# A change to a kernel

A Trainium2 kernel in raw Bass. Each change is traced through the code before it is run; then its result is given, and at the end why.

## The inputs

From the reference program:

~~~python
kernel_name = 'mk_conv_preact_d2_conv_nhwc64_r2_83c83b'
~~~

The reference program's inputs, by name, type and shape:

~~~text
x: float32 [32, 64, 32, 32]
L0_conv_qkv_w: float32 [64, 192]
L0_conv_qkv_b: float32 [192]
L0_conv_proj_w: float32 [64, 64]
L0_conv_proj_b: float32 [64]
L0_conv_meta_w1: float32 [2, 128]
L0_conv_meta_b1: float32 [128]
L0_conv_meta_w2: float32 [128, 4]
L0_conv_meta_b2: float32 [4]
L0_conv_tau: float32 [4]
L0_conv_ln1_g: float32 [64]
L0_conv_ln1_b: float32 [64]
L0_conv_ln2_g: float32 [64]
L0_conv_ln2_b: float32 [64]
L0_conv_ffn_w1: float32 [64, 256]
L0_conv_ffn_b1: float32 [256]
L0_conv_ffn_w2: float32 [256, 64]
L0_conv_ffn_b2: float32 [64]
L1_conv_conv_w: float32 [16, 64]
L1_conv_W1: float32 [448, 448]
L1_conv_b1: float32 [448]
L1_conv_W2: float32 [448, 448]
L1_conv_b2: float32 [448]
L1_conv_out_w: float32 [64, 7]
~~~

## The kernel

This version passes the check below. Parts that the changes do not touch are left out, as marked.

~~~python
from contextlib import ExitStack
import numpy as np
import concourse.bass as bass
from concourse import mybir
F32 = mybir.dt.float32
U32 = mybir.dt.uint32
ALU = mybir.AluOpType
ACT = mybir.ActivationFunctionType
X = mybir.AxisListType.X
B, C, H, W = 32, 64, 32, 32
PAIRS = B // 2
PIX = H * W
WS, SHIFT, HEADS = 8, 4, 4
DH = C // HEADS
TOK = WS * WS
# ... lines 16 to 19 left out
FFN = 4 * C
# ... lines 21 to 27 left out
TOP = 6
OC = C // 10 + 1
INDIM = TOP * C + TOK
MT = INDIM // 4
OUTDIM = TOK * OC
def after(eng, sem, count, limit=None):
    if isinstance(count, int):
        if limit is not None:
            count = min(count, limit)
        if count <= 0:
            return
    eng.wait_ge(sem, count)
def there(index, limit):
    return not isinstance(index, int) or 0 <= index < limit
def build(nc, x, qkv_w, proj_w, meta_w1, meta_b1, meta_w2, meta_b2, ffn_w1, ffn_b1, ffn_w2,
          conv_w, mlp_w1, mlp_b1, mlp_w2, mlp_b2, out_w, c_vecs, c_consts, c_rel, c_mask, c_iota,
          rec_dram, bias_dram, out):
    with ExitStack() as whole:
# ... lines 46 to 51 left out
        xs = sb(whole, "xs", [128, PAIRS, PIX])
# ... lines 53 to 56 left out
        ones = sum_image[:, C - DH:C + DH]
# ... lines 58 to 64 left out
        xu = xs[:, :, :].rearrange("c p (j n) -> c (p j) n", j=2)
        def gather_pieces(j):
            for wi in range(2):
                r = 16 * j + WS * wi + SHIFT
                rows = [(r, 0, WS)] if r + WS <= H else [(r, 0, H - r), (0, H - r, WS)]
                for r0, t0, t1 in rows:
# ... lines 71 to 77 left out
        def group_norm(stage, raw, dst, arrived, rstd_ps):
# ... lines 79 to 85 left out
            mean_rows = mean_group[:, C - DH:C + DH]
            def sum_rows(eng, bank, src):
                for e in range(2):
                    for g in range(4):
                        at = 128 * (2 * g + e)
                        last = eng.matmul(bank[32 * g:32 * (g + 1), 0:128], mean_rows, src[:, at:at + 128],
                                          start=(e == 0), stop=(e == 1))
                return last
            def fold(eng, dst, bank):
                return eng.tensor_reduce(dst, bank[:, 0:128].rearrange("c (h w) -> c w h", w=W), X, ALU.add)
            def place(eng, p, j, factors):
                for pc in gather_pieces(j):
                    img, win = piece(raw[:, p % RING], dst[:, 2 * p + j], *pc)
# ... lines 99 to 163 left out
        fw2_in, fw2 = (sb(whole, n, [128, 2, C]) for n in ("fw2_in", "fw2"))
# ... lines 165 to 168 left out
        wqk = sb(attention, "wqk", [128, 2, C])
        wq, wk = (wqk[:, n] for n in range(2))
        wv = sb(attention, "wv", [128, 128])
        wp = sb(attention, "wp", [128, C])
        bp = sb(attention, "bp", [128, 1])
        spread_keys = sb(attention, "spread_keys", [128, 2, 128])
        bias_q = sb(attention, "bias_q", [128, HEADS, TOK])
        mask = sb(attention, "mask", [128, 2, 2, TOK])
        bias_tab = sb(attention, "bias_tab", [128, 2, 2, 4, 2, TOK])
        vd = [sb(attention, f"vd{k}", [128, 2 * WIN, 2, 2, 2 * DH]) for k in range(2)]
        with ExitStack() as stage:
# ... lines 180 to 195 left out
            pw = sb(stage, "pw", [128, C])
# ... lines 197 to 216 left out
            for lo, hi in HALVES:
                loads += [(wqk[lo:hi], qkv_w[:, 0:2 * C].rearrange("c (t n) -> c t n", t=2)),
                          (wv[lo:hi, lo:hi], qkv_w[:, 2 * C:3 * C]), (pw[lo:hi, :], proj_w)]
# ... lines 220 to 228 left out
            def bias_scalar(act):
# ... lines 230 to 235 left out
                for qx in range(WS):
                    first = WS - 1 - qx
                    last = act.activation(by_dy[:, :, qx], by_dist[:, :, first:first + WS], ACT.Copy)
                last.then_inc(by_dy_ready, 1)
            def bias_spread(act):
                act.wait_ge(by_dy_ready, 1)
                for qy in range(WS):
                    first = WS - 1 - qy
                    last = act.activation(bias_rows[:, qy].rearrange("h x v u -> h v x u"),
                                          by_dy[:, first:first + WS], ACT.Copy)
# ... lines 246 to 249 left out
            def bias_load(act):
                act.wait_ge(bias_out, 16)
                for lo, hi in HALVES:
                    act.dma_start(bias_q[lo:hi], bias_dram.rearrange("h (q k) -> q h k", k=TOK)).then_inc(bias_in, 16)
            def bias_table(pool):
                pool.wait_ge(bias_in, 32)
                weights_there(pool)
                for j in range(2):
                    for hp in range(2):
                        for i in range(2):
                            shape = [128, 2, 2, TOK]
                            pool.tensor_tensor(bias_tab[:, j, hp, 2 * i:2 * i + 2],
                                               bias_q[:, 2 * hp:2 * hp + 2].unsqueeze(1).broadcast_to(shape),
                                               mask[:, j * i].unsqueeze(2).broadcast_to(shape), ALU.add)
# ... lines 264 to 273 left out
            with nc.Block() as block:
                @block.sync
                def _(sp):
                    sp.dma_start(consts[:, :], c_consts).then_inc(consts_in, 16)
                    for p in range(PAIRS):
                        after(sp, n1["first_half"], p - RING + 1)
                        after(sp, n1["second_half"], p - RING + 1)
                        for a, (lo, hi) in enumerate(HALVES):
                            sp.dma_start(raw[lo:hi, p % RING], x_pairs[a, :, p]).then_inc(x_in[p % RING], 16)
                @block.scalar
                def _(act):
                    act.preload_act_table_set(EXP_LN)
                    for dst, src in meta_loads:
                        act.dma_start(dst, src).then_inc(meta_in, 16)
# ... lines 288 to 292 left out
                def _(pool):
                    pool.memset(wv[:, :], 0.0).then_inc(zeroed, 1)
                    pool.wait_ge(zeroed, 1)
                    for dst, src in loads:
                        pool.dma_start(dst, src).then_inc(w_in, 16)
# ... lines 298 to 301 left out
                def _(dve):
# ... lines 303 to 310 left out
                    link(dve.tensor_scalar(mean_image, sum_image, 1.0 / C, None, ALU.mult))
                    link(dve.tensor_scalar(mean_group[:, :], sum_image, 1.0 / (C * H), None, ALU.mult))
                    def prepare(dve):
# ... lines 314 to 319 left out
                        link(dve.tensor_reduce(small[:, 0:1], pw[:, :], X, ALU.add))
                        link(dve.tensor_scalar(small[:, 1:2], small[:, 0:1], -1.0 / C, None, ALU.mult))
                        link(dve.tensor_scalar(wp[:, :], pw[:, :], small[:, 1:2], None, ALU.add))
# ... lines 323 to 325 left out
                        link(dve.tensor_tensor(bp[:, 0:1], bp[:, 0:1], bp_ps[:, 1:2], ALU.add))
# ... lines 327 to 337 left out
        with ExitStack() as stage:
            s = {k: sem(stage, k) for k in (
                "k_ps", "q_ps", "k_out", "q_out", "k_sq", "q_sq", "norm_ps", "norm_ln", "rnorm", "first_spread",
                "second_spread", "keys_even", "keys_odd", "queries", "v_ps", "v_out", "scores", "biased", "row_max",
                "shifted", "turned", "exped", "mixed", "sum_ln", "sum_recip", "heads", "proj_ps", "proj_out", "csq",
# ... lines 343 to 347 left out
            rv = sb(stage, "rv", [C, COLS])
# ... lines 349 to 351 left out
            sc = [sb(stage, f"sc{k}", [128, 4, 2, TOK]) for k in range(KEPT)]
            mx = [sb(stage, f"mx{k}", [128, 8]) for k in range(KEPT)]
            ob = [[sb(stage, f"ob{k}{a}", [128, COLS]) for a in range(2)] for k in range(2)]
            s_ps = [ps(stage, f"s_ps{k}", [128, 4, 2, TOK]) for k in range(2)]
# ... lines 356 to 359 left out
            mean_rows = mean_image[:, C - DH:C + DH]
            forward_zero = sem(stage, "forward_zero")
            def rows(n):
                return slice(32 * n, 32 * (n + 1))
# ... lines 364 to 378 left out
            def values(pe, p):
                if there(p, PAIRS):
                    pe.wait_ge(s["k_out"], 2 * p + 2)
                    for j in range(2):
                        for n in range(4):
                            cols = slice(128 * n, 128 * (n + 1))
                            last = pe.matmul(a_ps[j][:, cols], xu[:, 2 * p + j, cols], wv[:, :], start=True, stop=True)
                    last.then_inc(s["v_ps"], 1)
            def norms(pe, p):
                if there(p, PAIRS):
# ... lines 389 to 392 left out
                    for n, sq in enumerate((k_sq[0], k_sq[1], q_sq[0], q_sq[1])):
                        last = pe.matmul(n_ps[rows(n), :], sum_heads, sq[:, :], start=True, stop=True)
                    last.then_inc(s["norm_ps"], 1)
            def spread_first(pe, p):
                if there(p, PAIRS):
# ... lines 398 to 401 left out
                    for a in range(2):
                        pe.matmul(a_ps[a][:, :], spread_keys[rows(a), 0], rn[rows(a), :], start=True, stop=True)
                    for a in range(2):
                        last = pe.matmul(b_ps[a][:, :], spread_all[rows(2 + a)], rn[rows(2 + a), :], start=True, stop=True)
                    last.then_inc(s["first_spread"], 1)
            def spread_second(pe, p):
                if there(p, PAIRS):
                    pe.wait_ge(s["keys_even"], 2 * p + 2)
                    after(pe, s["proj_out"], 2 * (p - 2) + 2)
                    for a in range(2):
                        last = pe.matmul(a_ps[a][:, :], spread_keys[rows(a), 1], rn[rows(a), :], start=True, stop=True)
                    last.then_inc(s["second_spread"], 1)
            def score(pe, p, q):
                if there(p, PAIRS):
# ... lines 416 to 419 left out
                    for i, m, w in WINDOWS:
                        at = slice(TOK * (4 * i + 2 * m + w), TOK * (4 * i + 2 * m + w + 1))
                        for j in range(2):
                            row = rows(2 * j + hp)
                            last = pe.matmul(s_ps[j][TOK * w:TOK * (w + 1), 2 * i + m], qu[p % 2][a][row, at],
# ... lines 425 to 434 left out
            def mix(pe, p, a):
                if there(p, PAIRS):
                    pe.wait_ge(s["exped"], 8 * p + 4 * a + 4)
                    if a == 0:
                        if there(p + 1, PAIRS):
                            pe.wait_ge(s["queries"], 2 * (p + 1) + 2)
                        else:
                            pe.wait_ge(s["normed"], 2 * (p - 2) + 2)
                    else:
                        pe.wait_ge(s["heads"], 2 * p + 1)
                        if there(p + 2, PAIRS):
                            pe.wait_ge(s["q_out"], 2 * (p + 2) + 2)
                    for i, m, w in WINDOWS:
                        at = 4 * i + 2 * m + w
                        for j in range(2):
                            for hp in range(2):
                                pe.matmul(b_ps[0][rows(2 * j + hp), TOK * at:TOK * (at + 1)], vd[p % 2][:, WIN * j + at, a, hp],
                                          pt[a][2 * hp + j][:, 2 * i + m, TOK * w:TOK * (w + 1)], start=True, stop=True)
                    for j in range(2):
                        for hp in range(2):
                            last = pe.matmul(b_ps[1][rows(2 * j + hp), :], ones, pt[a][2 * hp + j][:, :, :],
                                             start=True, stop=True)
                    last.then_inc(s["mixed"], 1)
# ... lines 458 to 470 left out
            def variances(pe, p):
                if there(p, PAIRS):
# ... lines 473 to 477 left out
                    for j in range(2):
                        last = pe.matmul(n_ps[rows(j), :], mean_rows, csq[j][:, :], start=True, stop=True)
                    last.then_inc(s["var_ps"], 1)
            def spread_rstd(pe, p):
                if there(p, PAIRS):
# ... lines 483 to 487 left out
                    for j in range(2):
                        last = pe.matmul(b_ps[j][:, :], spread_image[rows(j)], rv[rows(j), :], start=True, stop=True)
# ... lines 490 to 509 left out
            def spread_values(act, p, j):
                if there(p, PAIRS):
                    act.wait_ge(s["v_ps"], p + 1)
                    after(act, s["mixed"], 2 * (p - 2) + 2)
# ... lines 514 to 519 left out
            def exponent(act, p, b):
                if there(p, PAIRS):
                    a, hp, j = b // 4, b // 2 % 2, b % 2
                    act.wait_ge(s["turned"], 8 * p + b + 1)
                    after(act, s["mixed"], 2 * (p - 1) + a + 1)
                    act.activation(pt[a][2 * hp + j][:, :, :], t_ps[:, :, :], ACT.Exp).then_inc(s["exped"], 1)
            def sum_recip(act, p, a):
                if there(p, PAIRS):
                    act.wait_ge(s["mixed"], 2 * p + a + 1)
# ... lines 529 to 537 left out
            def by_rows(act, p, j):
                if there(p, PAIRS):
                    act.wait_ge(s["skipped"], 2 * p + j + 1)
                    for i in range(2):
                        half = slice(TOK * 4 * i, TOK * 4 * (i + 1))
                        last = act.activation(xu[:, 2 * p + j, half].rearrange("c (y m x) -> c y m x", y=WS, m=4),
                                              cc[j][:, half].rearrange("c (m y x) -> c y m x", m=4, y=WS), ACT.Copy)
                    last.then_inc(s["unrolled"], 1)
            def var_log(act, p):
                if there(p, PAIRS):
                    act.wait_ge(s["var_ps"], p + 1)
                    after(act, s["rstd_ps"], p)
                    act.activation(rv[:, :], n_ps[0:C, :], ACT.Ln, bias=eps[0:C, 0:1]).then_inc(s["var_ln"], 1)
# ... lines 551 to 554 left out
            def bias_max(dve, p, b):
                if there(p, PAIRS):
# ... lines 557 to 559 left out
                    dve.tensor_tensor(sc[n % KEPT][:, :, :, :], s_ps[j][:, :, :, :], bias_tab[:, j, hp], ALU.add)\
# ... lines 561 to 585 left out
            def square(pool, p, a, src, dst, arrived, done):
                if there(p, PAIRS):
                    pool.wait_ge(s[arrived], 2 * p + a + 1)
                    after(pool, s["norm_ps"], p)
                    pool.tensor_tensor(dst[a][:, :], src[a][:, :], src[a][:, :], ALU.mult).then_inc(s[done], 1)
# ... lines 591 to 595 left out
            def shift(pool, p, b):
                if there(p, PAIRS):
# ... lines 598 to 600 left out
                    pool.tensor_tensor(v, v, mx[n % KEPT][:, :].unsqueeze(2).broadcast_to([128, 8, TOK]), ALU.subtract)\
                        .then_inc(s["shifted"], 1)
            def skip(pool, p, j):
                if there(p, PAIRS):
                    pool.wait_ge(s["normed"], 2 * p + j + 1)
                    pool.tensor_tensor(cc[j][:, :], xu[:, 2 * p + j], cc[j][:, :], ALU.add).then_inc(s["skipped"], 1)
            STEPS = range(PAIRS + 4)
            def tensor_step(pe, n):
# ... lines 609 to 614 left out
                mix(pe, n - 2, 0)
# ... lines 616 to 622 left out
                mix(pe, n - 2, 1)
# ... lines 624 to 692 left out
            with nc.Block() as block:
# ... lines 694 to 707 left out
                def _(sp):
                    sp.wait_ge(forward_zero, 1)
                    for dst, src in forward_loads:
                        sp.dma_start(dst, src).then_inc(forward_in, 16)
# ... lines 712 to 722 left out
        with ExitStack() as stage:
# ... lines 724 to 744 left out
            mean_rows = mean_image[:, C - DH:C + DH]
            group_rows = mean_group[:, C - DH:C + DH]
            def rows(n):
                return slice(32 * n, 32 * (n + 1))
            def hidden(pe, i, k, half):
                u = 4 * i + k
                if there(u, UNITS):
                    after(pe, s["gelu"], 4 * (u - 1) + 2 * half + 2)
                    for a, (lo, hi) in enumerate(HALVES):
                        last = pe.matmul(h_ps[2 * half + a][:, :], fw1[lo:hi, a, half], xu[lo:hi, u], start=True, stop=True)
# ... lines 755 to 766 left out
            def variances(pe, b):
                if there(b, SETS):
                    pe.wait_ge(s["csq"], 4 * b + 4)
                    after(pe, s["sqsum"], 2 * (b - 2) + 1)
                    for k in range(4):
                        last = pe.matmul(n_ps[rows(k), :], mean_rows, csq[:, k], start=True, stop=True)
                    last.then_inc(s["var_ps"], 1)
            def spread_rstd(pe, b, half):
                if there(b, SETS):
                    pe.wait_ge(s["rstd"], b + 1)
                    after(pe, s["scaled"], 4 * b + 2 * half)
                    for k in range(2):
                        r = rows(2 * half + k)
                        last = pe.matmul(r_ps[k][:, :], spread_image[r], rv[r, :], start=True, stop=True)
                    last.then_inc(s["rstd_ps"], 1)
            def sum_rows(pe, src):
                for e in range(2):
                    for g in range(4):
                        at = 128 * (2 * g + e)
                        last = pe.matmul(n_ps[rows(g), 0:128], group_rows, src[:, at:at + 128], start=(e == 0), stop=(e == 1))
# ... lines 787 to 839 left out
            def square_output(dve, i, k):
                u = 4 * i + k
                if there(u, UNITS):
                    dve.wait_ge(s["out"], u + 1)
                    after(dve, s["var_ps"], u // 4)
                    dve.scalar_tensor_tensor(csq[:, k], c_ps[:, :], fb2[:, 0:1], cc[:, u % 8], ALU.add, ALU.mult)\
# ... lines 846 to 852 left out
            def update(dve, b, k):
                u = 4 * b + k
                if there(u, UNITS):
                    dve.wait_ge(s["scaled"], u + 1)
                    dve.scalar_tensor_tensor(cc[:, u % 8], cc[:, u % 8], b12[:, 0:1], xu[:, u], ALU.add, ALU.add)\
# ... lines 858 to 862 left out
            def place(dve, b, k):
                u = 4 * b + k
                if there(u, UNITS):
# ... lines 866 to 870 left out
                    for r0, c0, t0, t1, w0, w1 in unroll_pieces(j):
                        dst, src = (t.rearrange("c (h w) -> c h w", w=W)[:, r0:r0 + t1 - t0, c0:c0 + w1 - w0]
                                    for t in (x1[:, p], xr[:, p % 2]))
                        last = dve.tensor_tensor(dst, src, rolled[:, t0:t1, w0:w1], ALU.add)
                    last.then_inc(s["placed"], 1)
            def fold(dve, dst):
                return dve.tensor_reduce(dst, n_ps[:, 0:128].rearrange("c (h w) -> c w h", w=W), X, ALU.add)
# ... lines 878 to 882 left out
            def centre(dve, b, k):
                p = 2 * b + k
                if there(p, PAIRS):
                    dve.wait_ge(s["mean"], p + 1)
                    dve.tensor_tensor(xs[:, p].rearrange("c (h w) -> c h w", w=W),
# ... lines 888 to 951 left out
            with nc.Block() as block:
                @block.sync
                def _(sp):
                    for lo, hi in HALVES:
                        sp.dma_start(cw_in[lo:hi, :], conv_w).then_inc(s["w_in"], 16)
                    for p in range(PAIRS):
                        after(sp, s["placed"], 2 * p - 2)
                        for a, (lo, hi) in enumerate(HALVES):
                            sp.dma_start(xr[lo:hi, p % 2], x_pairs[a, :, p]).then_inc(x_back[p % 2], 16)
                @block.gpsimd
                def _(pool):
# ... lines 963 to 973 left out
                    for p in range(PAIRS):
                        pool.wait_ge(s["centred"], p + 1)
                        after(pool, s["sq_ps"], p - 1)
                        pool.tensor_tensor(square[:, p % 2], xs[:, p], xs[:, p], ALU.mult).then_inc(s["square"], 1)
                @block.vector
                def _(dve):
# ... lines 980 to 982 left out
                        ins.then_inc(s["chain"], 1)
                        dve.wait_ge(s["chain"], links[0])
                    dve.wait_ge(forward_in, 16 * len(forward_loads))
                    link(dve.tensor_reduce(fsum[:, :, 0], fw2_in[:, :, :], X, ALU.add))
                    link(dve.tensor_scalar(fsum[:, :, 1], fsum[:, :, 0], -1.0 / C, None, ALU.mult))
                    link(dve.tensor_tensor(fw2[:, :, :], fw2_in[:, :, :],
                                           fsum[:, :, 1].unsqueeze(2).broadcast_to([128, 2, C]), ALU.add))
                    dve.wait_ge(s["b2_mean"], 1)
                    link(dve.tensor_tensor(fb2[:, :], ffn_bias, c_ps[:, 0:1], ALU.subtract))
                    link(dve.tensor_tensor(fb1s[:, :], fb1[:, :], c_ps[:, 1:3], ALU.add))
                    link(dve.tensor_tensor(b12[:, :], b1, b2, ALU.add))
                    assert links[0] == FORWARD_LINKS
                    for n in STEPS:
                        vector_step(dve, n)
                @block.tensor
                def _(pe):
                    pe.wait_ge(forward_in, 16 * len(forward_loads))
                    pe.matmul(c_ps[:, 0:1], mean_image, ffn_bias, start=True, stop=True)
                    for m in range(2):
                        last = pe.matmul(c_ps[:, m + 1:m + 2], fw1[:, 0, m], b1, start=True, stop=True)
                    last.then_inc(s["b2_mean"], 1)
                    for n in STEPS:
                        tensor_step(pe, n)
                @block.scalar
                def _(act):
                    act.wait_ge(forward_in, 16 * len(forward_loads))
                    act.wait_ge(s["chain"], FORWARD_LINKS)
                    for n in range(SETS + 1):
                        scalar_step(act, n)
        yt = xs[:, :, :].rearrange("c p (g n) -> c p g n", g=8)
        scores = sb(whole, "scores_sb", [128, PAIRS, 8, 2])
        raw_scores = sb(whole, "raw_scores", [128, PAIRS, 8, 2 * 2])
        tail_in = sem(whole, "tail_in")
        tail_zero = sem(whole, "tail_zero")
        w1 = sb(whole, "w1", [128, TOP // 2, INDIM])
        w1s = sb(whole, "w1s", [128, INDIM])
        w2 = sb(whole, "w2", [MT, 4, OUTDIM])
        mb = sb(whole, "mb", [MT, 4])
        mb2r = sb(whole, "mb2r", [128, OUTDIM])
        ow = sb(whole, "ow", [128, 128])
        iota = sb(whole, "iota", [128, TOK])
        PICKS = 32
        r = sb(whole, "r", [128, 2, 64, PICKS])
        st_t = sb(whole, "st_t", [128, 2, 256])
        tail_loads = [(iota[:, :], c_iota),
                      (w1[:, :, :], mlp_w1[0:TOP * C].rearrange("(s k) n -> k s n", k=2 * C)),
# ... lines 1029 to 1035 stand in the diff
            ynow = sb(stage, "ynow", [128, 2, PIX])
            rstd = sb(stage, "rstd", [128, PAIRS, W])
            turn_ps = [ps(stage, f"turn_ps{k}", [128, 2, TURN]) for k in range(4)]
            var_ps = ps(stage, "var_ps", [128, COLS])
            POOL_ROWS, VECTOR_ROWS = range(0, 1), range(1, 4)
            def turns(eng, step):
                for p in range(2):
                    step(p, p)
                with eng.Fori(1, PAIRS // 2) as i:
                    step(2 * i, 0)
                    step(2 * i + 1, 1)
            def blocks(k, gp):
                return ynow[:, k, 128 * gp:128 * (gp + 1)]
            def scale(eng, p, k, rows_of_blocks, done):
                after(eng, s["turned"], 4 * (p - 1))
                shape = [128, 4, WS, WS]
                for gy in rows_of_blocks:
                    last = eng.tensor_tensor(
                        ynow[:, k].rearrange("c (y x h w) -> c y x h w", y=4, x=4, h=WS)[:, gy],
                        xs[:, p].rearrange("c (y h x w) -> c y x h w", y=4, x=4, h=WS)[:, gy],
                        rstd[:, p].rearrange("c (x w) -> c x w", x=4).unsqueeze(2).broadcast_to(shape), ALU.mult)
                last.then_inc(s[done], 1)
            def tensor_turn(pe, m, k):
                after(pe, s["scaled_a"], m + 1)
                after(pe, s["scaled_b"], m + 1)
                for b in range(4):
                    after(pe, s["turn_copied"], 4 * m - 3 + b)
                    for c in range(2):
                        last = pe.matmul(turn_ps[b][:, c], blocks(k, 2 * b + c), turn[:, 2 * b + c],
                                         start=True, stop=True)
                    last.then_inc(s["turned"], 1)
            def scalar_turn(act, m, k):
                for b in range(4):
                    after(act, s["turned"], 4 * m + 1 + b)
                    act.activation(yt[:, m, 2 * b:2 * b + 2], turn_ps[b][:, :, 0:128], ACT.Copy)
                    act.activation(raw_scores[:, m, 2 * b:2 * b + 2], turn_ps[b][:, :, 128:TURN], ACT.Copy)\
                       .then_inc(s["turn_copied"], 1)
            with nc.Block() as block:
                @block.sync
                def _(sp):
                    sp.wait_ge(tail_zero, 1)
                    for dst, src in tail_loads:
                        sp.dma_start(dst, src).then_inc(tail_in, 16)
                @block.gpsimd
                def _(pool):
                    pool.memset(ow[:, :], 0.0).then_inc(tail_zero, 1)
                    pool.memset(st_t[:, :, :], 0.0)
                    pool.memset(r[:, 0], 0.0)
                    pool.wait_ge(s["rstd"], 1)
                    turns(pool, lambda p, k: scale(pool, p, k, POOL_ROWS, "scaled_a"))
                    pool.memset(r[:, 1], 0.0).then_inc(tail_zero, 1)
                @block.vector
                def _(dve):
                    dve.wait_ge(s["rstd"], 1)
                    turns(dve, lambda p, k: scale(dve, p, k, VECTOR_ROWS, "scaled_b"))
                @block.scalar
                def _(act):
                    act.preload_act_table_set(EXP_LN)
                    every = rstd[:, :, :].rearrange("c p w -> c (p w)")
                    act.wait_ge(s["var_ps"], 1)
                    act.activation(every, var_ps[:, :], ACT.Ln, bias=eps[:, 0:1]).then_inc(s["ln"], 1)
                    act.wait_ge(s["ln"], 1)
                    act.activation(every, every, ACT.Exp, scale=-0.5).then_inc(s["rstd"], 1)
                    turns(act, lambda p, k: scalar_turn(act, p, k))
                @block.tensor
                def _(pe):
                    pe.matmul(var_ps[:, :], spread_image, sqsums[:, :, :].rearrange("c p w -> c (p w)"),
                              start=True, stop=True).then_inc(s["var_ps"], 1)
                    turns(pe, lambda p, k: tensor_turn(pe, p, k))
        with ExitStack() as stage:
            s = {k: sem(stage, "t_" + k) for k in (
                "own", "rows", "exped", "pick", "picked_t", "picked_a", "picked_b", "st_t", "st_copied", "gathered",
                "gathered_copied", "feat_ps", "feat_a", "feat_b", "hid_ps", "hid", "rec_ps", "rec", "mixed",
                "added", "stored")}
            rec_out = [sem(stage, f"rec_out{h}") for h in range(2)]
            rec_in = [sem(stage, f"rec_in{h}") for h in range(2)]
            e = sb(stage, "e", [128, 4, TOK])
            pr, st, cm = (sb(stage, n, [128, 4, TOK]) for n in ("pr", "st", "cm"))
            esum = sb(stage, "esum", [128, 4])
            top = sb(stage, "top", [128, 4, 8])
            tidx = sb(stage, "tidx", [128, 4, 8], U32)
            tidf = sb(stage, "tidf", [128, 4, 8])
            zeros = sb(stage, "zeros", [128, TOK])
            sel = sb(stage, "sel", [128, TOP, 4, TOK])
            picked = [sb(stage, f"picked{k}", [128, 4, 128]) for k in range(2)]
# ... lines 1121 to 1127 stand in the diff
                lo, hi = HALVES[b]
                return copy(
                    r[lo:hi, t, :, 2 * (TOP * b + 3 * half):2 * (TOP * b + 3 * half + 3)]
                    .rearrange("c p (s a) -> c s p a", a=2),
                    psb[n % 2][lo:hi, 0:384].rearrange("c (s p a) -> c s p a", s=3, a=2))
            def spread_feat(copy, n, a):
                lo, hi = HALVES[a]
                src = psb[6 + n % 2][lo:hi, :].rearrange("c (m x) -> c m x", x=PICKS)[:, :, 0:4 * TOP]
                src = src.rearrange("c m (b s q a) -> c m b s q a", b=2, q=2, a=2)
                for q, (q_lo, q_hi) in enumerate(HALVES):
# ... lines 1138 to 1158 stand in the diff
                        for a, (lo, hi) in enumerate(HALVES):
                            sp.dma_start(out_pairs[a, :, p], x1[lo:hi, p]).then_inc(s["stored"], 16)
                    store(0)
                    with sp.Fori(1, PAIRS) as p:
                        store(p)
                    sp.wait_ge(s["stored"], 32 * PAIRS)
                @block.vector
                def _(dve):
                    links = [0]
                    def link(ins):
                        links[0] += 1
                        ins.then_inc(s["pick"], 1)
                        dve.wait_ge(s["pick"], links[0])
                    for b, (lo, hi) in enumerate(HALVES):
                        last = dve.tensor_copy(scores[lo:hi], raw_scores[lo:hi, :, :, 2 * b:2 * b + 2])
                    last.then_inc(s["own"], 1)
                    dve.memset(zeros[:, :], 0.0)
                    dve.wait_ge(tail_in, 16 * len(tail_loads))
                    dve.wait_ge(s["exped"], 2)
                    full = [128, 4, TOK]
                    link(dve.tensor_reduce(esum[:, :], e[:, :, :], X, ALU.add))
                    link(dve.reciprocal(esum[:, :], esum[:, :]))
                    link(dve.tensor_tensor(pr[:, :, :], e[:, :, :], esum[:, :].unsqueeze(2).broadcast_to(full), ALU.mult))
                    for t in range(4):
                        last = dve.max(top[:, t], pr[:, t])
                    link(last)
                    for t in range(4):
                        last = dve.max_index(tidx[:, t], top[:, t], pr[:, t])
                    link(last)
                    link(dve.tensor_copy(tidf[:, :, :], tidx[:, :, :]))
                    for k in range(TOP):
                        last = dve.tensor_tensor(sel[:, k], iota[:, :].unsqueeze(1).broadcast_to(full),
                                                 tidf[:, :, k:k + 1].broadcast_to(full), ALU.is_equal)
                    link(last)
                    link(dve.tensor_reduce(st[:, :, :].rearrange("c t l -> c (t l)"),
                                           sel[:, :, :, :].rearrange("c k t l -> c (t l) k"), X, ALU.add))
                    for t in range(4):
                        last = dve.tensor_tensor_scan(cm[:, t], st[:, t], zeros[:, :], 0.0, ALU.add, ALU.add)
                    link(last)
                    link(dve.tensor_tensor(cm[:, :, :], cm[:, :, :], st[:, :, :], ALU.mult))
                    link(dve.tensor_tensor(st[:, :, :], st[:, :, :], pr[:, :, :], ALU.subtract))
                    link(dve.tensor_tensor(st[:, :, :], st[:, :, :], pr[:, :, :], ALU.add))
                    for k in range(TOP):
                        last = dve.scalar_tensor_tensor(sel[:, k].rearrange("c t l -> c (t l)"),
                                                        cm[:, :, :].rearrange("c t l -> c (t l)"), float(k + 1),
                                                        st[:, :, :].rearrange("c t l -> c (t l)"),
                                                        ALU.is_equal, ALU.mult)
                    link(last)
                    assert links[0] == N_PICK
                    dve.wait_ge(tail_zero, 2)
                    for n in range(4):
                        dve.wait_ge(s["picked_t"], n + 1)
                        spread_picks(dve.tensor_copy, n, n // 2, n % 2, 0).then_inc(s["picked_a"], 1)
                    dve.wait_ge(s["st_t"], 1)
                    for b, (lo, hi) in enumerate(HALVES):
                        last = dve.tensor_copy(st_t[lo:hi].rearrange("c a (n b) -> c a n b", b=2)[:, :, :, b],
                                               psb[2][lo:hi, 0:256].rearrange("c (n a) -> c a n", a=2))
                    last.then_inc(s["st_copied"], 1)
                    for n in range(8):
                        dve.wait_ge(s["feat_ps"], n + 1)
                        spread_feat(dve.tensor_copy, n, 0).then_inc(s["feat_a"], 1)
# ... lines 1220 to 1235 stand in the diff
                        return act.activation(dst, src, ACT.Copy)
                    act.preload_act_table_set(EXP_LN)
                    for t in range(2):
                        act.wait_ge(s["rows"], t + 1)
                        act.activation(e[:, 2 * t:2 * t + 2], psb[t][:, 0:128].rearrange("c (b l) -> c b l", b=2),
                                       ACT.Exp).then_inc(s["exped"], 1)
                    act.wait_ge(tail_zero, 2)
                    for n in range(4):
                        act.wait_ge(s["picked_t"], n + 1)
                        spread_picks(copy, n, n // 2, n % 2, 1).then_inc(s["picked_b"], 1)
                    def spread(n):
                        act.wait_ge(s["feat_ps"], n + 1)
                        spread_feat(copy, n, 1).then_inc(s["feat_b"], 1)
                    for n in range(8):
                        act.wait_ge(s["gathered"], n + 1)
                        after(act, s["feat_ps"], n - 1)
                        copy(picked[n % 2][:, :, :], psb[4 + n % 2][:, :].rearrange("c (m k) -> c m k", m=4))\
                            .then_inc(s["gathered_copied"], 1)
                        if n >= 1:
                            spread(n - 1)
                    spread(7)
# ... lines 1257 to 1262 stand in the diff
                    for t in range(2):
                        pe.transpose(psb[t][:, 0:128], scores[:, 8 * t:8 * t + 8].rearrange("c p g a -> c (p g a)"),
                                     ident).then_inc(s["rows"], 1)
                    pe.wait_ge(s["pick"], N_PICK)
                    pe.wait_ge(s["exped"], 2)
                    for n in range(4):
                        t, half = n // 2, n % 2
                        after(pe, s["picked_a"], n - 1)
                        after(pe, s["picked_b"], n - 1)
                        for k in range(3):
                            last = pe.transpose(psb[n % 2][:, 128 * k:128 * (k + 1)],
                                                sel[:, 3 * half + k, 2 * t:2 * t + 2].rearrange("c b l -> c (b l)"),
                                                ident)
                        last.then_inc(s["picked_t"], 1)
                    for t in range(2):
                        last = pe.transpose(psb[2][:, 128 * t:128 * (t + 1)],
                                            st[:, 2 * t:2 * t + 2].rearrange("c b l -> c (b l)"), ident)
                    last.then_inc(s["st_t"], 1)
                    pe.wait_ge(s["picked_a"], 4)
                    pe.wait_ge(s["picked_b"], 4)
                    def gather(n):
                        after(pe, s["gathered_copied"], n - 1)
                        for m in range(16):
                            p, gp, j = 2 * n + m // 8, m % 8, m % 4
                            last = pe.matmul(psb[4 + n % 2][PICKS * j:PICKS * (j + 1), 128 * (m // 4):128 * (m // 4 + 1)],
                                             r[:, p // 8, 8 * (p % 8) + gp], yt[:, p, gp], start=True, stop=True)
                        last.then_inc(s["gathered"], 1)
                    def turn_back(n):
                        pe.wait_ge(s["gathered_copied"], n + 1)
                        after(pe, s["feat_a"], n - 1)
                        after(pe, s["feat_b"], n - 1)
                        for m in range(4):
                            last = pe.transpose(psb[6 + n % 2][:, 128 * m:128 * (m + 1)], picked[n % 2][:, m], ident)
                        last.then_inc(s["feat_ps"], 1)
                    gather(0)
                    for n in range(1, 8):
                        gather(n)
                        turn_back(n - 1)
                    turn_back(7)
                    pe.wait_ge(s["feat_a"], 8)
                    pe.wait_ge(s["feat_b"], 8)
                    pe.wait_ge(s["st_copied"], 1)
                    pe.wait_ge(tail_in, 16 * len(tail_loads))
                    for m in range(4):
                        cols = slice(MT * m, MT * (m + 1))
                        for k in range(TOP // 2):
                            pe.matmul(psb[m][0:MT, :], w1[:, k, cols], feat[:, k].rearrange("c a n -> c (a n)"),
                                      start=(k == 0), stop=False)
                        pe.matmul(psb[m][0:MT, :], w1s[:, cols], st_t[:, :, :].rearrange("c a n -> c (a n)"),
                                  start=False, stop=True).then_inc(s["hid_ps"], 1)
                    pe.wait_ge(s["hid"], 4)
                    for i, t in enumerate(ROW_TILES):
                        for m in range(4):
# ... lines 1316 to 1336 stand in the diff
    ident = np.eye(128, dtype=np.float32)
    image = (rows[:, None] // C == rows[None, :] // C).astype(np.float32)
    half, head, copy = rows // DH % 2, rows // 4 % HEADS, rows % 4
    same = (half[:, None] == rows[None, :] // C) & (head[:, None] == rows[None, :] % C // DH) & (copy[:, None] == 0)
    spreads = [same, same & (head[:, None] % 2 == 0), same & (head[:, None] % 2 == 1),
               (half[:, None] == rows[None, :] // C) & (rows[:, None] % DH == 0)]
    spreads = [a.astype(np.float32) for a in spreads]
    part = rows[0:2 * DH]
    sum_heads = ((rows[:, None] // C == part[None, :] // DH)
                 & (rows[:, None] % C // DH == part[None, :] // 4 % HEADS)).astype(np.float32)
    at = np.arange(1 - WS, WS)
    rel = -np.stack(np.meshgrid(at, at, indexing="ij"), 0).reshape(2, -1).astype(np.float32)
    rel = (np.sign(rel) * np.log1p(np.abs(rel))).astype(np.float32)
    mask = np.zeros((128, 2, 2, TOK), np.float32)
    for low in range(2):
        for m in range(2):
            for w in range(2):
                ty, tx = np.arange(TOK) // WS, np.arange(TOK) % WS
                region = 2 * (low & (ty >= WS - SHIFT)) + ((m & w) & (tx >= WS - SHIFT))
                differ = region[:, None] != region[None, :]
                mask[TOK * w:TOK * (w + 1), low, m] = np.where(differ, -100.0, 0.0)
    iota = np.tile(np.arange(TOK, dtype=np.float32), (128, 1))
    return {"c_consts": np.concatenate([ident, image, *spreads, sum_heads], axis=1), "c_rel": rel, "c_mask": mask,
            "c_iota": iota}
_L0 = ["qkv_w", "proj_w", "meta_w1", "meta_b1", "meta_w2", "meta_b2", "ffn_w1", "ffn_b1", "ffn_w2"]
_VECTORS = ["qkv_b", "proj_b", "ln1_g", "ln1_b", "ln2_g", "ln2_b", "ffn_b2", "tau"]
_L1 = ["conv_w", "W1", "b1", "W2", "b2", "out_w"]
_INS = ["x"] + [f"L0_conv_{n}" for n in _L0] + [f"L1_conv_{n}" for n in _L1]
def kernel(**inputs):
    import concourse.bacc as _bacc
    from concourse.bass_utils import run_bass_kernel_spmd as _run
    nc = _bacc.Bacc("TRN2", target_bir_lowering=False, num_devices=1)
    arrays, args = {}, []
    given = {name: np.asarray(inputs[name]) for name in _INS}
    vectors = {name: np.asarray(inputs[f"L0_conv_{name}"]) for name in _VECTORS}
    given["L0_conv_ffn_b1"] = given["L0_conv_ffn_b1"].reshape(2, 128).T
    tau_rows = np.tile(np.repeat(vectors.pop("tau"), 4), 8)
    vectors = np.concatenate([a.reshape(-1, C) for a in vectors.values()]).T
    vectors = np.ascontiguousarray(np.concatenate([np.tile(vectors, (2, 1)), tau_rows[:, None]], axis=1))
    given["L1_conv_b1"] = given["L1_conv_b1"].reshape(4, MT).T
    given["L1_conv_conv_w"] = given["L1_conv_conv_w"].T
    given["L1_conv_out_w"] = given["L1_conv_out_w"].T
    given = {name: np.ascontiguousarray(a) for name, a in given.items()}
    for name, a in (given | {"c_vecs": vectors} | shape_constants()).items():
        arrays[f"in_{name}_dram"] = a
        args.append(nc.dram_tensor(f"in_{name}_dram", a.shape, mybir.dt.from_np(a.dtype), kind="ExternalInput").ap())
    args.append(nc.dram_tensor("rec_scratch", (512, OUTDIM), F32, kind="Internal").ap())
    args.append(nc.dram_tensor("bias_scratch", (HEADS, TOK * TOK), F32, kind="Internal").ap())
    args.append(nc.dram_tensor("out_0_dram", (B, C, H, W), F32, kind="ExternalOutput").ap())
# ... lines 1386 to 1388 left out
~~~

## The check

Each version is built for the chip and then run in the instruction-level simulator with its race detector on. The run must end, and the outputs must be finite and agree with the reference within bounds. A version can fail by a data race, a semaphore race, a deadlock, NaN or inf, wrong values, a read of memory that it has not written, or a refusal by the build. The simulator fills memory that was never written with NaN and refuses most reads of bytes that still belong to an earlier tile.

## Change 1, to the kernel above

~~~diff
--- before.py
+++ after.py
@@ -1029,7 +1029,8 @@
                       (w2[:, :, :], mlp_w2.rearrange("(m k) n -> k m n", k=MT)), (mb[:, :], mlp_b1),
                       (mb2r[:, :], mlp_b2.rearrange("(a n) -> a n", a=1).broadcast_to([128, OUTDIM]))]
         for a, (lo, hi) in enumerate(HALVES):
-            tail_loads += [(w1s[lo:hi, :], mlp_w1[TOP * C:INDIM]), (ow[OC * a:OC * (a + 1), lo:hi], out_w)]
+            tail_loads += [(w1s[lo:hi, :], mlp_w1[TOP * C:INDIM])]
+            tail_loads += [(ow[32 * q + OC * a:32 * q + OC * (a + 1), lo:hi], out_w) for q in range(4)]
         with ExitStack() as stage:
             s = {k: sem(stage, "y_" + k) for k in
                  ("var_ps", "ln", "rstd", "scaled_a", "scaled_b", "turned", "turn_copied")}
@@ -1121,7 +1122,7 @@
             feat = sb(stage, "feat", [128, TOP // 2, 2, 256])
             hid = sb(stage, "mlp_hid", [MT, 4, COLS])
             rec = r[:, :, :, :].rearrange("c t n x -> c (t n x)")[:, 0:4 * OUTDIM].rearrange("c (t n) -> c t n", t=4)
-            grid = yt.rearrange("o p g n -> o p (g n)")
+            grid = xs[:, 0:4]
             psb = [ps(stage, f"bank{k}", [128, COLS]) for k in range(8)]
             ROW_TILES = (0, 2, 1, 3)
             def spread_picks(copy, n, t, half, b):
@@ -1138,21 +1139,23 @@
                     last = copy(feat[q_lo:q_hi, :, a, 32 * n:32 * (n + 1)].rearrange("c s (m b) -> c m b s", b=2),
                                 src[:, :, :, :, q, a])
                 return last
+            def spread_rec(eng, h, a):
+                eng.wait_ge(rec_out[h], 32)
+                rows = rec_dram[256 * a + 128 * h:256 * a + 128 * (h + 1)]
+                for q in range(4):
+                    first = 32 * q + OC * a
+                    src = rows.rearrange("(k q g) (o l) -> q o k g l", k=2, q=4, l=TOK)[q]
+                    dst = grid[first:first + OC, 2 * h:2 * h + 2].rearrange("o k (g l) -> o k g l", l=TOK)
+                    for k in range(2):
+                        eng.dma_start(dst[:, k], src[:, k]).then_inc(rec_in[h], 16)
             with nc.Block() as block:
                 @block.sync
                 def _(sp):
                     for i, t in enumerate(ROW_TILES):
                         sp.wait_ge(s["rec"], i + 1)
                         sp.dma_start(rec_dram[128 * t:128 * (t + 1), :], rec[:, t]).then_inc(rec_out[i // 2], 16)
-                        if i % 2 == 0:
-                            continue
-                        h = i // 2
-                        sp.wait_ge(rec_out[h], 32)
-                        for a in range(2):
-                            rows = slice(256 * a + 128 * h, 256 * a + 128 * (h + 1))
-                            sp.dma_start(grid[OC * a:OC * (a + 1), 8 * h:8 * (h + 1)]
-                                         .rearrange("o p (g l) -> o (p g) l", l=TOK),
-                                         rec_dram[rows].rearrange("r (o l) -> o r l", l=TOK)).then_inc(rec_in[h], 16)
+                        if i % 2 == 1:
+                            spread_rec(sp, i // 2, 0)
                     out_pairs = out.rearrange("(a p) c h w -> a c p (h w)", a=2)
                     def store(p):
                         sp.wait_ge(s["added"], 2 * p + 2)
@@ -1220,16 +1223,11 @@
                     for i, t in enumerate(ROW_TILES):
                         dve.wait_ge(s["rec_ps"], i + 1)
                         dve.tensor_tensor(rec[:, t], psb[4 + i][:, 0:OUTDIM], mb2r[:, :], ALU.add).then_inc(s["rec"], 1)
-                    def add(p):
+                    for p in range(PAIRS):
                         for half in range(2):
-                            dve.wait_ge(s["mixed"], 2 * p + half + 1)
+                            dve.wait_ge(s["mixed"], p // 4 + 1)
                             v = x1[:, p, COLS * half:COLS * (half + 1)]
-                            dve.tensor_tensor(v, v, psb[half][:, :], ALU.add).then_inc(s["added"], 1)
-                    add(0)
-                    add(1)
-                    with dve.Fori(1, PAIRS // 2) as i:
-                        add(2 * i)
-                        add(2 * i + 1)
+                            dve.tensor_tensor(v, v, psb[2 * (p % 4) + half][:, :], ALU.add).then_inc(s["added"], 1)
                 @block.scalar
                 def _(act):
                     def copy(dst, src):
@@ -1257,6 +1255,8 @@
                     for m in range(4):
                         act.wait_ge(s["hid_ps"], m + 1)
                         act.activation(hid[:, m], psb[m][0:MT, :], ACT.Relu, bias=mb[:, m:m + 1]).then_inc(s["hid"], 1)
+                    for h in range(2):
+                        spread_rec(act, h, 1)
                 @block.tensor
                 def _(pe):
                     pe.wait_ge(s["own"], 1)
@@ -1316,21 +1316,20 @@
                             last = pe.matmul(psb[4 + i][:, 0:OUTDIM], hid[:, m, 128 * t:128 * (t + 1)], w2[:, m],
                                              start=(m == 0), stop=(m == 3))
                         last.then_inc(s["rec_ps"], 1)
-                    def mix(p):
-                        for half in range(2):
-                            after(pe, s["added"], 2 * p - 1 + half)
-                            for y in range(2):
-                                blk = grid[:, p].rearrange("o (y x h w) -> o y h x w", y=4, x=4, h=8)[:, 2 * half + y]
-                                last = pe.matmul(psb[half][:, 256 * y:256 * (y + 1)], ow[:, :], blk,
-                                                 start=True, stop=True)
-                            last.then_inc(s["mixed"], 1)
-                    for h in range(2):
-                        pe.wait_ge(rec_in[h], 32)
-                        mix(8 * h)
-                        mix(8 * h + 1)
-                        with pe.Fori(4 * h + 1, 4 * (h + 1)) as i:
-                            mix(2 * i)
-                            mix(2 * i + 1)
+                    def mix(k):
+                        for q in range(4):
+                            after(pe, s["added"], 8 * (k - 1) + 2 * q + 2)
+                            rows = slice(32 * q, 32 * q + 2 * OC)
+                            blk = grid[rows, k].rearrange("o (y x h w) -> o y h x w", y=4, x=4, h=8)
+                            for y in range(4):
+                                last = pe.matmul(psb[2 * q + y // 2][:, 256 * (y % 2):256 * (y % 2 + 1)], ow[rows, :],
+                                                 blk[:, y], start=True, stop=True)
+                        last.then_inc(s["mixed"], 1)
+                    pe.wait_ge(s["rec"], len(ROW_TILES))
+                    for k in range(4):
+                        if k % 2 == 0:
+                            pe.wait_ge(rec_in[k // 2], 256)
+                        mix(k)
 N_PICK = 13
 def shape_constants():
     rows = np.arange(128)
~~~

### Trace

1. Hunks in order.
   - `tail_loads`: `ow` now gets four copies, at rows `32*q + OC*a`. `w1s` is unchanged, and the list grows.
   - `grid`: formerly the `yt` view, now `xs[:, 0:4]`.
   - `spread_rec` is new. It reads `rec_dram`, writes `grid` in eight DMAs per (h, a), and touches `rec_out` and `rec_in`. SP issues a=0 where it formerly issued both halves.
   - DVE: the runtime loop becomes `for p in range(PAIRS)`, over all eight `psb` banks, with `mixed` and `added`.
   - ACT: it issues `spread_rec(act, h, 1)` after the `hid` activations.
   - PE: `mix(k)` handles four pairs of images, one pair per 32-row group, writing banks `2*q + y//2`. There are new waits on `rec` and on `rec_in` at 256.

2. `ow` loads. C=64 gives OC=7. For q=0 the rows are 0:7 (a=0) and 7:14 (a=1); for q=3 they are 96:103 and 103:110. Each destination is [7, 64], the size the old load had. The regions are disjoint, and the highest row is 109, inside 128. The other column half of each row must be zero: `pool.memset(ow[:, :], 0.0).then_inc(tail_zero, 1)` writes it, and SP issues the loads after `sp.wait_ge(tail_zero, 1)`. The second `tail_zero` increment comes later on the same Pool queue, with a scale phase between, so the first wait means this memset.

3. Load count. The list holds 5 loads from the literal, then 1+4 per a, so 15. DVE and PE wait `16 * len(tail_loads)`, which is 240, the total. The length is taken after the list is complete. PE takes that wait before the hidden-layer matmuls, hence before `ow` is read. Closed.

4. Does writing `grid` destroy data still needed? `yt` is a view of `xs`, and `gather` reads `yt[:, p, gp]` for every image. SP's first grid DMA waits `rec_out[0]` at 32, which follows `rec`, then `rec_ps`, on PE matmuls issued after all gathers. The Trainium skill's TensorE page states that matmuls start and complete in program order, so all gathers have ended. In addition PE waits `feat_a` and `feat_b` at 8, which rest on `gathered_copied`. ACT's DMAs also wait `rec_out`, so the same chain covers them. The earlier ACT writes of `yt` lie before `gather`. Closed.

5. `rec_out`. `ROW_TILES = (0, 2, 1, 3)`: i=0 and 1 store row tiles 0 and 2 (rows 0:128 and 256:384) into `rec_out[0]`; i=2 and 3 store rows 128:256 and 384:512 into `rec_out[1]`. `spread_rec` reads from `256*a + 128*h`: for h=0, rows 0 and 256; for h=1, rows 128 and 384. The wait of 32 is the full total of two DMAs, so partial counts cannot satisfy it. Two engines waiting on one semaphore consume nothing. Closed.

6. Shapes and mapping in `spread_rec`. The 128 rows split as k=2, q=4, g=16; the 448 columns as o=7, l=64. After `[q]` the source is [7, 2, 16, 64]. The destination `grid[first:first+7, 2h:2h+2]` is [7, 2, 1024], viewed as [7, 2, 16, 64]. Per k both sides are [7, 16, 64]. Row 64k+16q+g of tile h belongs to pair 8h+4k+q in the old layout, where each image of a pair took 16 rows. The new slot is `grid[32q.., 2h+k]`, and with p=8h+4k+q, p//4=2h+k and p%4=q. First: p=0 is at q=0, slot 0. Middle: p=9 has h=1, k=0, q=1, slot 2. Last: p=15 has h=1, k=1, q=3, slot 3. The partition axis is o alone in dim 0, with no later dim crossing partitions, so the SBUF page's rule holds.

7. `rec_in` counts. Per (h, a) there are 4*2=8 DMAs of 16, so 128; SP and ACT together give 256 per h. PE waits 256. Could mixed increments from two queues meet the wait early? No: 256 is the whole total, so every DMA must have finished. The DMA page's warning about sharing concerns intermediate values, and none is waited on.

8. Queue cycle. SP runs i=0, i=1, a spread for h=0, then i=2 and i=3, all waiting only on `rec`. `rec` comes from DVE after `rec_ps`, which needs `hid`; ACT's four `hid` activations precede its DMAs. PE waits `rec` at 4, then `rec_in`. DVE's adds come after all four `rec` additions. No wait points backward.

9. PSUM reuse before `mix(0)`. Banks 0-3 held the hidden layer, read by ACT; PE waited `hid` at 4. Banks 4-7 held `psb[4 + i]`, read by the DVE `rec` additions; `pe.wait_ge(s["rec"], len(ROW_TILES))` covers all four. Without that wait q=2 and q=3 would hit banks still being read; with it the suspicion closes. The older reads of `psb[2]` (`st_copied`) and of `psb[6 + n % 2]` (`feat_a`, `feat_b`) were waited on earlier.

10. Matmul operands. The stationary operand is `ow[32q:32q+14, :]`, [14, 128]; the moving operand is `grid[32q:32q+14, k]` as y,h,x,w, with `blk[:, y]` giving [14, 8, 4, 8], 256 columns. Both start at the same 32-row group, which the TensorE page requires to be 0, 32, 64 or 96. K=14 fits in each group, including 96. All 14 grid rows are written (7 by SP, 7 by ACT), and stale rows 14-31 are not read. Output y goes to bank 2q + y//2 at column 256*(y%2): half = y//2, as the old `2 * half + y` had it. Two `start=True` matmuls share a bank on disjoint columns, and neither accumulates afterward, so cleared bits do not matter.

11. Do different row tiles share a bank? The PSUM page warns that two row tiles writing one bank at once collide. Here q=0 uses banks 0,1, q=1 uses 2,3, q=2 uses 4,5 and q=3 uses 6,7. Bank 0 is rewritten only by q=0 of the next k. The previous writers of banks 4-7 with wider row tiles had finished by the `rec` wait, and those of banks 0-3 by the `hid` wait. Closed.

12. `mixed` and `added`. Each `mix(k)` increments `mixed` once, on its last matmul (q=3, y=3). Matmul completion in order makes that stand for all 16. DVE waits `p // 4 + 1`: p=0 waits 1, p=7 waits 2, p=15 waits 4. Additions follow p then half, so `added` is 2p+2 after pair p. PE's reuse wait: for k=0 the counts are -6, -4, -2, 0, all skipped by `after`. k=1, q=0 waits 2 (pair 0 read from banks 0,1); k=2, q=1 waits 12 (pair 5); k=3, q=3 waits 24 (pair 11). Each is exactly the last reader of the pair of banks about to be written. While PE writes banks 0,1 for k=1, DVE reads banks 2,3 or later, so no bank is shared.

13. DVE and stores. `v` and one `psb` operand: one PSUM input and one SBUF input, output SBUF, all [128, 512], and that is legal. The store wait `2 * p + 2` on `added` keeps its meaning for all 16 pairs. The removed loops carried no other waits; the old `rec_in` wait at 32 is replaced. `rows` and `h` are local names and shadow nothing used later.

14. Weighing. No fault was met. The riskiest new access is the rewriting of banks 4-7 by `mix(0)`, closed by `pe.wait_ge(s["rec"], len(ROW_TILES))`; next is `grid` over live `yt`, closed by `eng.wait_ge(rec_out[h], 32)`. The counts, shapes and layouts agree, so the forecast is that the version passes. The remaining doubt is whether the build accepts the 14-row operands.

Verdict before the run: it passes the check (chance of passing: 90 in 100).

### Result

The version passed the check. It also gave the right result on a Trainium2 chip.

## Why change 1 passed

A near version failed with a data race:

~~~text
PsumBankConflict: PSUM bank conflict (core 0): PE WRITE(bank6) and the earlier DVE READ(bank6) both use PSUM bank 6, partitions 0-31, and nothing orders them: the earlier instruction is DVE instruction #927 and engine PE is only synchronized with DVE instructions through #926.
Prior Instruction I-10614 : DVE TensorTensor wait:S[t_rec_ps]>=3 out=[dt.float32@r_set+448:[[4096, 128], [1, 448]]] in=[dt.float32@bank6_set:[[512, 128], [1, 448]], dt.float32@mb2r_set:[[448, 128], [1, 448]]] op=AluOpType.add  update:S[t_rec]++1
[cut]
~~~

From that version to this one:

~~~diff
--- before.py
+++ after.py
@@ -1326,4 +1326,5 @@
                                                  blk[:, y], start=True, stop=True)
                         last.then_inc(s["mixed"], 1)
+                    pe.wait_ge(s["rec"], len(ROW_TILES))
                     for k in range(4):
                         if k % 2 == 0:
~~~

The place most likely to break is the first reuse of PSUM banks 6 and 7. Each `psb[4 + i]` is read by DVE in `dve.tensor_tensor(rec[:, t], psb[4 + i]..., ALU.add)`, and the new `mix(0)` writes banks 0 to 7, where the old one used only `psb[half]`, banks 0 and 1. That choice of banks kept the old kernel clear of those reads.

The new `rec_in[0]` wait of 256 reaches back through `rec_out[0]` to `rec` at 2, so it orders the additions for i=0 and i=1 (banks 4 and 5). It does not cover i=2 and i=3 (banks 6 and 7). For k=0 the `added` counts are -6, -4, -2 and 0, which `after` skips. `pe.wait_ge(s["rec"], len(ROW_TILES))` supplies the missing order, with 4.

The near version differs by that one line. Its message names PE writing bank 6 against the addition with `t_rec_ps` at 3, so i=2 and output `r_set+448`, t=1. PE was synchronized only through #926, one short of #927.

The deciding rule, from the skill's PSUM page and the message, is that two engines' accesses to one bank and quadrant must be ordered. This version also ran correctly on a chip; the near version on a chip is not run.

The trace in hindsight. The forecast was right. Step 9 decided it, with the wait on `rec` at 4.

Step 9 is false in part: "Without that wait q=2 and q=3 would hit banks still being read". Only q=3 would. Banks 4 and 5, used by q=2, are read for i=0 and i=1; the stores on `rec_out[0]` wait on those additions, `spread_rec` waits 32 there, and PE waits 256 on `rec_in[0]`. Banks 6 and 7 are the exposed ones, as the message's bank 6 agrees.

Step 8 is also loose where it has SP "all waiting only on `rec`": each spread waits `rec_out[h]` at 32. SP's own earlier stores raise that semaphore, so no cycle follows.

The counts of 15 loads, 256 on `rec_in`, and 2, 12 and 24 on `added` recount correctly. The result settles step 14's doubt: the build accepts the 14-row operands.

To carry over. When a change spreads matmul outputs over more PSUM banks, list the last reader of every newly used bank and check that the writer's waits reach it; a wait through DMAs may cover only the first part of the readers, as `rec_in[0]` did here.
